# Expert-weight staging widened from two raw buffers to four, the two extra ones placed in the idle input tile

A Trainium2 kernel in raw Bass, reviewed for correctness before it was run.

## The reference

~~~python
import numpy as np
import jax
import jax.numpy as jnp
def _softmax(x, axis=-1):
    return jax.nn.softmax(x, axis=axis)
def _gelu(x):
    return jax.nn.gelu(x, approximate=True)
def _silu(x):
    return jax.nn.silu(x)
def _sigmoid(x):
    return jax.nn.sigmoid(x)
def _layernorm(x, axis=-1, eps=1e-05):
    m = jnp.mean(x, axis=axis, keepdims=True)
    v = jnp.var(x, axis=axis, keepdims=True)
    return (x - m) / jnp.sqrt(v + eps)
def _scatter_add(tgt, idx, src, axis=0):
    return tgt.at[idx].add(src)
def _segment_sum(src, seg, n):
    return jax.ops.segment_sum(src, seg, n)
kernel_name = 'mk_xattn_seq_d1_seqx_r8_4beb77'
def setup_inputs(seed: int=0):
    np.random.seed(seed)
    _w = jnp.asarray
    def _rec_inputs():
        import jax
        import jax.numpy as jnp
        _rk = jax.random.key(seed)
        x = -0.0002928 + 1 * jax.random.normal(jax.random.fold_in(_rk, 1), (16, 64, 128), jnp.float32)
        _lenS = 64 - jax.random.randint(jax.random.fold_in(_rk, 7), (16,), 0, max(1, 64 // 4) + 1, jnp.int32)
        _lenS2 = 64 - jax.random.randint(jax.random.fold_in(_rk, 8), (16,), 0, max(1, 64 // 4) + 1, jnp.int32)
        _ctx_1024P = jax.random.normal(jax.random.fold_in(_rk, 11), (16, 16, 128), jnp.float32)
        _ctx_1024c = jax.random.dirichlet(jax.random.fold_in(_rk, 511), 0.3 * jnp.ones((16,), jnp.float32), (16, 64))
        _ctx_1024t = jnp.einsum('bsk,bkd->bsd', _ctx_1024c, _ctx_1024P)
        _ctx_1024t = _ctx_1024t * jax.lax.rsqrt(jnp.mean(jnp.square(_ctx_1024t)) + 1e-12) * 0.953939
        ctx_1024 = -1.39393e-06 + 0.999914 * (_ctx_1024t + 0.3 * jax.random.normal(jax.random.fold_in(_rk, 611), (16, 64, 128), jnp.float32))
        return (x, ctx_1024)
    x, ctx_1024 = _rec_inputs()
    def _L0_xattn_setup():
        import jax, jax.numpy as jnp
        import numpy as np
        B, S, SE, D, H, FF, E, K = (2, 256, 256, 128, 16, 512, 8, 2)
        HD = D // H
        def _layernorm(x, g, b):
            m = x.mean(-1, keepdims=True)
            v = ((x - m) ** 2).mean(-1, keepdims=True)
            return (x - m) / jnp.sqrt(v + 1e-05) * g + b
        def _attn(q_in, k_in, v_in, wq, bq, wk, bk, wv, bv, wo, bo, causal):
            Bq, Sq, Dm = q_in.shape
            Sk = k_in.shape[1]
            Q = (q_in @ wq + bq).reshape(Bq, Sq, H, HD)
            Kp = (k_in @ wk + bk).reshape(Bq, Sk, H, HD)
            V = (v_in @ wv + bv).reshape(Bq, Sk, H, HD)
            scores = jnp.einsum('bqhd,bkhd->bhqk', Q, Kp) / jnp.sqrt(jnp.float32(HD))
            if causal:
                mask = jnp.tril(jnp.ones((Sq, Sk), bool))
                scores = jnp.where(mask, scores, -jnp.inf)
            a = jax.nn.softmax(scores, axis=-1)
            o = jnp.einsum('bhqk,bkhd->bqhd', a, V).reshape(Bq, Sq, Dm)
            return o @ wo + bo
        def _moe(x, rw, rb, w1, b1, w2, b2):
            T = x.shape[0] * x.shape[1]
            xf = x.reshape(T, D)
            router_weights = jax.nn.softmax(xf @ rw + rb, axis=-1)
            topw, topi = jax.lax.top_k(router_weights, K)
            topw = jax.nn.softmax(topw, axis=-1)
            combine = jnp.zeros((T, E), xf.dtype).at[jnp.arange(T)[:, None], topi].add(topw)
            h = jax.nn.gelu(jnp.einsum('td,edf->etf', xf, w1) + b1[:, None, :], approximate=False)
            eo = jnp.einsum('etf,efd->etd', h, w2) + b2[:, None, :]
            out = jnp.einsum('etd,te->td', eo, combine)
            return out.reshape(x.shape)
        key = jax.random.key(seed)
        ks = jax.random.split(key, 32)
        w = lambda k, shape: jax.random.normal(k, shape, jnp.float32) * 0.02
        inp = {'x': jax.random.normal(ks[0], (B, S, D), jnp.float32), 'encoder_output': jax.random.normal(ks[1], (B, SE, D), jnp.float32), 'sa_wq': w(ks[2], (D, D)), 'sa_bq': jnp.zeros((D,), jnp.float32), 'sa_wk': w(ks[3], (D, D)), 'sa_bk': jnp.zeros((D,), jnp.float32), 'sa_wv': w(ks[4], (D, D)), 'sa_bv': jnp.zeros((D,), jnp.float32), 'sa_wo': w(ks[5], (D, D)), 'sa_bo': jnp.zeros((D,), jnp.float32), 'ca_wq': w(ks[6], (D, D)), 'ca_bq': jnp.zeros((D,), jnp.float32), 'ca_wk': w(ks[7], (D, D)), 'ca_bk': jnp.zeros((D,), jnp.float32), 'ca_wv': w(ks[8], (D, D)), 'ca_bv': jnp.zeros((D,), jnp.float32), 'ca_wo': w(ks[9], (D, D)), 'ca_bo': jnp.zeros((D,), jnp.float32), 'ln1_g': jnp.ones((D,), jnp.float32), 'ln1_b': jnp.zeros((D,), jnp.float32), 'ln2_g': jnp.ones((D,), jnp.float32), 'ln2_b': jnp.zeros((D,), jnp.float32), 'ln3_g': jnp.ones((D,), jnp.float32), 'ln3_b': jnp.zeros((D,), jnp.float32), 'router_w': w(ks[10], (D, E)), 'router_b': jnp.zeros((E,), jnp.float32), 'e_w1': w(ks[11], (E, D, FF)), 'e_b1': jnp.zeros((E, FF), jnp.float32), 'e_w2': w(ks[12], (E, FF, D)), 'e_b2': jnp.zeros((E, D), jnp.float32)}
        return inp
    _L0_xattn_all = _L0_xattn_setup()
    _L0_xattn_in = {k: v for k, v in _L0_xattn_all.items() if k in ('sa_wq', 'sa_bq', 'sa_wk', 'sa_bk', 'sa_wv', 'sa_bv', 'sa_wo', 'sa_bo', 'ca_wq', 'ca_bq', 'ca_wk', 'ca_bk', 'ca_wv', 'ca_bv', 'ca_wo', 'ca_bo', 'ln1_g', 'ln1_b', 'ln2_g', 'ln2_b', 'ln3_g', 'ln3_b', 'router_w', 'router_b', 'e_w1', 'e_b1', 'e_w2', 'e_b2')}
    del _L0_xattn_all
    return {'x': x, 'ctx_1024': ctx_1024, 'L0_xattn_sa_wq': _L0_xattn_in['sa_wq'], 'L0_xattn_sa_bq': _L0_xattn_in['sa_bq'], 'L0_xattn_sa_wk': _L0_xattn_in['sa_wk'], 'L0_xattn_sa_bk': _L0_xattn_in['sa_bk'], 'L0_xattn_sa_wv': _L0_xattn_in['sa_wv'], 'L0_xattn_sa_bv': _L0_xattn_in['sa_bv'], 'L0_xattn_sa_wo': _L0_xattn_in['sa_wo'], 'L0_xattn_sa_bo': _L0_xattn_in['sa_bo'], 'L0_xattn_ca_wq': _L0_xattn_in['ca_wq'], 'L0_xattn_ca_bq': _L0_xattn_in['ca_bq'], 'L0_xattn_ca_wk': _L0_xattn_in['ca_wk'], 'L0_xattn_ca_bk': _L0_xattn_in['ca_bk'], 'L0_xattn_ca_wv': _L0_xattn_in['ca_wv'], 'L0_xattn_ca_bv': _L0_xattn_in['ca_bv'], 'L0_xattn_ca_wo': _L0_xattn_in['ca_wo'], 'L0_xattn_ca_bo': _L0_xattn_in['ca_bo'], 'L0_xattn_ln1_g': _L0_xattn_in['ln1_g'], 'L0_xattn_ln1_b': _L0_xattn_in['ln1_b'], 'L0_xattn_ln2_g': _L0_xattn_in['ln2_g'], 'L0_xattn_ln2_b': _L0_xattn_in['ln2_b'], 'L0_xattn_ln3_g': _L0_xattn_in['ln3_g'], 'L0_xattn_ln3_b': _L0_xattn_in['ln3_b'], 'L0_xattn_router_w': _L0_xattn_in['router_w'], 'L0_xattn_router_b': _L0_xattn_in['router_b'], 'L0_xattn_e_w1': _L0_xattn_in['e_w1'], 'L0_xattn_e_b1': _L0_xattn_in['e_b1'], 'L0_xattn_e_w2': _L0_xattn_in['e_w2'], 'L0_xattn_e_b2': _L0_xattn_in['e_b2']}
def reference(x, ctx_1024, L0_xattn_sa_wq, L0_xattn_sa_bq, L0_xattn_sa_wk, L0_xattn_sa_bk, L0_xattn_sa_wv, L0_xattn_sa_bv, L0_xattn_sa_wo, L0_xattn_sa_bo, L0_xattn_ca_wq, L0_xattn_ca_bq, L0_xattn_ca_wk, L0_xattn_ca_bk, L0_xattn_ca_wv, L0_xattn_ca_bv, L0_xattn_ca_wo, L0_xattn_ca_bo, L0_xattn_ln1_g, L0_xattn_ln1_b, L0_xattn_ln2_g, L0_xattn_ln2_b, L0_xattn_ln3_g, L0_xattn_ln3_b, L0_xattn_router_w, L0_xattn_router_b, L0_xattn_e_w1, L0_xattn_e_b1, L0_xattn_e_w2, L0_xattn_e_b2):
    import jax
    import jax.numpy as jnp
    def _L0_xattn_ref(x, encoder_output, sa_wq, sa_bq, sa_wk, sa_bk, sa_wv, sa_bv, sa_wo, sa_bo, ca_wq, ca_bq, ca_wk, ca_bk, ca_wv, ca_bv, ca_wo, ca_bo, ln1_g, ln1_b, ln2_g, ln2_b, ln3_g, ln3_b, router_w, router_b, e_w1, e_b1, e_w2, e_b2):
        import jax, jax.numpy as jnp
        import numpy as np
        B, S, SE, D, H, FF, E, K = (2, 256, 256, 128, 16, 512, 8, 2)
        HD = D // H
        def _layernorm(x, g, b):
            m = x.mean(-1, keepdims=True)
            v = ((x - m) ** 2).mean(-1, keepdims=True)
            return (x - m) / jnp.sqrt(v + 1e-05) * g + b
        def _attn(q_in, k_in, v_in, wq, bq, wk, bk, wv, bv, wo, bo, causal):
            Bq, Sq, Dm = q_in.shape
            Sk = k_in.shape[1]
            Q = (q_in @ wq + bq).reshape(Bq, Sq, H, HD)
            Kp = (k_in @ wk + bk).reshape(Bq, Sk, H, HD)
            V = (v_in @ wv + bv).reshape(Bq, Sk, H, HD)
            scores = jnp.einsum('bqhd,bkhd->bhqk', Q, Kp) / jnp.sqrt(jnp.float32(HD))
            if causal:
                mask = jnp.tril(jnp.ones((Sq, Sk), bool))
                scores = jnp.where(mask, scores, -jnp.inf)
            a = jax.nn.softmax(scores, axis=-1)
            o = jnp.einsum('bhqk,bkhd->bqhd', a, V).reshape(Bq, Sq, Dm)
            return o @ wo + bo
        def _moe(x, rw, rb, w1, b1, w2, b2):
            T = x.shape[0] * x.shape[1]
            xf = x.reshape(T, D)
            router_weights = jax.nn.softmax(xf @ rw + rb, axis=-1)
            topw, topi = jax.lax.top_k(router_weights, K)
            topw = jax.nn.softmax(topw, axis=-1)
            combine = jnp.zeros((T, E), xf.dtype).at[jnp.arange(T)[:, None], topi].add(topw)
            h = jax.nn.gelu(jnp.einsum('td,edf->etf', xf, w1) + b1[:, None, :], approximate=False)
            eo = jnp.einsum('etf,efd->etd', h, w2) + b2[:, None, :]
            out = jnp.einsum('etd,te->td', eo, combine)
            return out.reshape(x.shape)
        x = _layernorm(x + _attn(x, x, x, sa_wq, sa_bq, sa_wk, sa_bk, sa_wv, sa_bv, sa_wo, sa_bo, True), ln1_g, ln1_b)
        x = _layernorm(x + _attn(x, encoder_output, encoder_output, ca_wq, ca_bq, ca_wk, ca_bk, ca_wv, ca_bv, ca_wo, ca_bo, False), ln2_g, ln2_b)
        x = _layernorm(x + _moe(x, router_w, router_b, e_w1, e_b1, e_w2, e_b2), ln3_g, ln3_b)
        return x
    x = _L0_xattn_ref(x, ctx_1024, L0_xattn_sa_wq, L0_xattn_sa_bq, L0_xattn_sa_wk, L0_xattn_sa_bk, L0_xattn_sa_wv, L0_xattn_sa_bv, L0_xattn_sa_wo, L0_xattn_sa_bo, L0_xattn_ca_wq, L0_xattn_ca_bq, L0_xattn_ca_wk, L0_xattn_ca_bk, L0_xattn_ca_wv, L0_xattn_ca_bv, L0_xattn_ca_wo, L0_xattn_ca_bo, L0_xattn_ln1_g, L0_xattn_ln1_b, L0_xattn_ln2_g, L0_xattn_ln2_b, L0_xattn_ln3_g, L0_xattn_ln3_b, L0_xattn_router_w, L0_xattn_router_b, L0_xattn_e_w1, L0_xattn_e_b1, L0_xattn_e_w2, L0_xattn_e_b2)
    return x
_drawn_inputs = setup_inputs
def setup_inputs(seed=0):
    import zlib
    import numpy as np
    out = dict(_drawn_inputs(seed))
    spreads = {'L0_xattn_sa_bq': (0.0, 0.8),
     'L0_xattn_sa_bk': (0.0, 2.0),
     'L0_xattn_sa_bv': (0.0, 0.1),
     'L0_xattn_sa_bo': (0.0, 0.1),
     'L0_xattn_ca_bq': (0.0, 2.0),
     'L0_xattn_ca_bk': (0.0, 2.0),
     'L0_xattn_ca_bv': (0.0, 0.311),
     'L0_xattn_ca_bo': (0.0, 0.1),
     'L0_xattn_ln1_g': (1.0, 0.2),
     'L0_xattn_ln1_b': (0.0, 0.1),
     'L0_xattn_ln2_g': (1.0, 0.2),
     'L0_xattn_ln2_b': (0.0, 0.1),
     'L0_xattn_ln3_g': (1.0, 0.2),
     'L0_xattn_ln3_b': (0.0, 0.1),
     'L0_xattn_router_b': (0.0, 0.1),
     'L0_xattn_e_b1': (0.0, 0.517),
     'L0_xattn_e_b2': (0.0, 0.1)}
    factors = {'L0_xattn_sa_wq': 8.0,
     'L0_xattn_sa_wk': 8.0,
     'L0_xattn_sa_wv': 3.289,
     'L0_xattn_ca_wq': 8.0,
     'L0_xattn_ca_wk': 8.0}
    for name, (base, spread) in spreads.items():
        noise = np.random.default_rng([zlib.crc32(name.encode()), seed]).standard_normal(out[name].shape)
        drawn = base * np.exp(spread * noise) if base else spread * noise
        out[name] = jnp.asarray(drawn.astype(out[name].dtype))
    for name, factor in factors.items():
        out[name] = (out[name] * factor).astype(out[name].dtype)
    return out
~~~

## The kernel before

This version passed the check below.

Parts that the change does not touch are left out, as marked.

~~~python
from contextlib import ExitStack
import concourse.bass as bass
from concourse import mybir
F32 = mybir.dt.float32
F32R = mybir.dt.float32r
BF16 = mybir.dt.bfloat16
ALU = mybir.AluOpType
ACT = mybir.ActivationFunctionType
AX = mybir.AxisListType
P = 128
D = 128
SEQ = 64
HEADS = 16
HD = D // HEADS
EPS = 1e-5
MASKED = -1e30
def build_decoder_layer(nc, x, ctx, sa, ca, ln, router_w, router_b, w1, b1, w2, b2, out):
    NSEQ = x.shape[0]
    TILES = NSEQ * SEQ // P
    UNITS = 2 * TILES
    E, _, FF = w1.shape
    FC = FF // P
    CH = 512
    CHUNKS = TILES * P // CH
    TPC = CH // P
    STEPS = CHUNKS * E
    SCALE = float(HD) ** -0.5
    HP = HEADS // 2
    SW = HEADS * SEQ
    SETW = 2 * TPC * SW
    x_tok = x.rearrange("(t b) s d -> (b s) t d", b=2)
    ctx_tok = ctx.rearrange("(t b) s d -> (b s) t d", b=2)
    out_tok = out.rearrange("(t b) s d -> (b s) t d", b=2)
    w1_v = w1.rearrange("e d f -> d e f")
    w2_v = w2.rearrange("e (k p) d -> p e k d", p=P)
    att = [sa, ca]
    with ExitStack() as stack:
        def sb(name, shape, dt=F32):
            return stack.enter_context(nc.sbuf_tensor(name, shape, dt))
        def ps(name, shape):
            return stack.enter_context(nc.psum_tensor(name, shape, F32))
        def sem(name):
            return stack.enter_context(nc.semaphore(name))
# ... lines 44 to 46 left out
        dve_ps = ps("dve_ps", [P, 512])
        LOGITS = 256
        x_sb = sb("x_sb", [P, TILES, D])
        keysT = sb("keysT", [P, 2, NSEQ, SEQ])
        VW = 4 * HD + 2
        vals = sb("vals", [P, 2, TILES, HP, VW])
        wqkvo = {(a, n): sb(f"w{n}{a}", [D, D]) for a in range(2) for n in "qkvo"}
        NB1 = E * FC
        bias_rows = sb("bias_rows", [NB1 + E, D])
        bias_cols = sb("bias_cols", [P, NB1 + E])
        col = {n: sb(f"col_{n}", [D, 1]) for n in ["bq0", "bk0", "bq1", "bk1", "g0", "b0", "g1", "b1"]}
        bc = {n: sb(f"bc_{n}", [P, D]) for n in ["bv0", "bv1", "bo0", "bo1", "g0", "b0", "g2", "b2"]}
        rb_bc = sb("rb_bc", [P, E])
        rw_sb = sb("rw_sb", [D, E])
        select = sb("select", [2 * E, E, P], F32R)
        ident = sb("ident", [P, P])
        ident_bf = sb("ident_bf", [P, P], BF16)
        mask_bf = sb("mask_bf", [P, 512], BF16)
        own_head = sb("own_head", [P, HEADS])
        neg_half = sb("neg_half", [P, TILES])
        rank = sb("rank", [P, E])
        w1_raw = sb("w1_raw", [D, 2, FF])
        w1_hi = sb("w1_hi", [D, E, FF], F32R)
        w1_lo = sb("w1_lo", [D, E, FF], F32R)
        y2T_hi = sb("y2T_hi", [P, TILES * P], F32R)
        y2T_lo = sb("y2T_lo", [P, TILES * P], F32R)
        qT = sb("qT", [P, 2, P])
        top = sb("top", [P, 2, HEADS])
        probs = sb("probs", [P, 2, SW])
        probsT = sb("probsT", [P, 2, SW])
        weighed = sb("weighed", [P, 2, 512])
        rsum = sb("rsum", [P, 2, HEADS])
        mixed = sb("mixed", [P, 2, D])
        mixedT = sb("mixedT", [P, 2, P])
        summed = sb("summed", [P, 2, D])
        stats = sb("stats", [P, 2, 6])
        mv = sb("mv", [P, 2, 2])
        veps = sb("veps", [P, 2])
        rstd = sb("rstd", [P, 2])
        xn = sb("xn", [P, 2, D])
        gx = sb("gx", [P, D])
        res = sb("res", [P, 2, TILES, D])
        ctx_sb = sb("ctx_sb", [P, TILES, D])
        yT = sb("yT", [P, 2, TILES * P])
        r_one = sb("r_one", [P, 8, TILES])
        gate = sb("gate", [P, TILES, E])
        gate_parts = sb("gate_parts", [P, TILES, 2, E], F32R)
        early = ExitStack()
        def early_sb(name, shape):
            return early.enter_context(nc.sbuf_tensor(name, shape, F32))
        spread = early_sb("spread", [P, 2, SETW])
        keys_bd = spread[:].rearrange("p s (b h k) -> p s b h k", h=HEADS, k=SEQ)
        srcT = early_sb("srcT", [P, 2, TILES * P])
        early.close()
        w2_hi, w2_lo = (sb(n, [P, E, FC, D], F32R) for n in ("w2_hi", "w2_lo"))
        h_hi, h_lo = (sb(n, [P, 2 * FC, CH], F32R) for n in ("h_hi", "h_lo"))
        gate_rows = sb("gate_rows", [2 * E, TILES * P], F32R)
        h_raw = probs[:].rearrange("p s (n t) -> p (s n) t", t=CH)
        acc = probsT[:, 0]
        term = probsT[:, 1].rearrange("p (n t) -> p n t", n=2)
        gate_all = yT[:, 0].rearrange("p (n t) -> p n t", n=2)[:, :, 0:CH]
        r_buf = vals[:, 0].rearrange("p t h v -> p (t h v)")[:, 0:9 * TILES * E].rearrange(
            "p (n t e) -> p n t e", n=9, t=TILES)
        normed = weighed[:].rearrange("p c (t d) -> p (c t) d", d=D)
        y3 = x_sb
        st3 = sb("st3", [P, TILES, 6])
        mv3 = sb("mv3", [P, TILES, 2])
        ve3 = sb("ve3", [P, TILES])
        rstd3 = sb("rstd3", [P, TILES])
        src_in = [[sem(f"src_in{a}{i}") for i in range(2)] for a in range(2)]
        w_in = {k: sem(f"w_in_{k[1]}{k[0]}") for k in wqkvo}
        col_in = {k: sem(f"col_in_{k}") for k in col if k[0:2] in ("bq", "bk")}
        bv_in = [sem(f"bv_in{a}") for a in range(2)]
        lnp_in, bo0_in, bias_in, small_in, bias_done = (
            sem("lnp_in"), sem("bo0_in"), sem("bias_in"), sem("small_in"), sem("bias_done"))
        biasT_ready = sem("biasT_ready")
        keys_in = [sem(f"keys_in{s}") for s in range(4)]
        w1_in = [sem(f"w1_in{e}") for e in range(E)]
        w2_in = [sem(f"w2_in{e}") for e in range(E)]
        zeroed, vals_zeroed = sem("zeroed"), [sem(f"vals_zeroed{a}") for a in range(2)]
        consts = sem("consts")
        pro_ready, pro_act, pro_dve = sem("pro_ready"), sem("pro_act"), sem("pro_dve")
        spread_act, spread_dve = sem("spread_act"), sem("spread_dve")
        q_ready, q_used = sem("q_ready"), sem("q_used")
        scores_ready, max_ready, shifted = sem("scores_ready"), sem("max_ready"), sem("shifted")
        probs_ready, probsT_ready, probsT_copied = sem("probs_ready"), sem("probsT_ready"), sem("probsT_copied")
        pv_ready, weighed_ready, weighedT_ready = sem("pv_ready"), sem("weighed_ready"), sem("weighedT_ready")
# ... lines 134 to 137 left out
        xn_ready, xnT_ready, yT_ready = sem("xn_ready"), sem("xnT_ready"), sem("yT_ready")
        res0_ready, gx_ready, res_ready = sem("res0_ready"), sem("gx_ready"), sem("res_ready")
        w1_hi_ready, w1_lo_ready = sem("w1_hi_ready"), sem("w1_lo_ready")
        y2T_hi_ready, y2T_lo_ready = sem("y2T_hi_ready"), sem("y2T_lo_ready")
        logits_ready, logits_used, rchain, r_exp_in, r_exp = sem("logits_ready"), sem("logits_used"), sem("rchain"), sem("r_exp_in"), sem("r_exp")
        gate_parts_ready = sem("gate_parts_ready")
        gateT_ready, gate_rows_ready, gate_all_ready = sem("gateT_ready"), sem("gate_rows_ready"), sem("gate_all_ready")
        w2_hi_ready, w2_lo_ready, h_hi_ready, h_lo_ready = (
            sem("w2_hi_ready"), sem("w2_lo_ready"), sem("h_hi_ready"), sem("h_lo_ready"))
        gate_cast, select_ready, term_ready, accT_ready, accT_used = sem("gate_cast"), sem("select_ready"), sem("term_ready"), sem("accT_ready"), sem("accT_used")
        up_ready, gelu_ready, down_ready, acc_ready = sem("up_ready"), sem("gelu_ready"), sem("down_ready"), sem("acc_ready")
# ... lines 149 to 155 left out
        OPENING = [n for n, o in enumerate(side) if o[4] is None]
        def side_bank(n):
            if side[n][4] is not None:
                return scores_ps[:, (side[n][4] + 1) % 2, 0, :]
            return scores_ps[:, n // 2, n % 2, :] if n < 4 else probsT_ps[:, n - 4, :]
        def read_count(n):
            who = side[n][3]
            return (pro_act if who == "act" else pro_dve), sum(o[3] == who for o in side[:n + 1])
        def product(what, a, part):
            return next(n for n, o in enumerate(side) if o[:3] == (what, a, part))
        def side_of(rnd):
            return next((n for n, o in enumerate(side) if o[4] == rnd), None)
        B1_ROUND = TILES + 4
        ACT_HEADS = 6
        FIRST_SPREAD = [slice(0, 2), slice(2, 2 * TPC)]
        PARTS = [(c * TPC, TPC) for c in range(CHUNKS - 1)] + [(TILES - TPC, TPC // 2), (TILES - TPC // 2, TPC // 2)]
        LATE = len(PARTS) - 1
        def summed_bank(p):
            return probsT_ps[:, (E - 1) % 2, :] if p < LATE - 1 else scores_ps[:, 0, p - LATE + 1, :]
        cast_bank = [dve_ps, act_ps]
        def up_bank(n):
            return scores_ps[:, n % 2, n % FC // 2, :]
        EXP1_STEP, EXP2_STEP, ROWS_STEP = 2, 3, E - 2
        block = stack.enter_context(nc.Block())
        @block.sync
        def _(sp):
            half = TILES // 2
            def column(n, v):
                return sp.dma_start(col[n][:], v.rearrange("(d a) -> d a", a=1))
            def load_w(a, n):
                sp.dma_start(wqkvo[a, n][:], att[a]["w" + n]).then_inc(w_in[a, n], 16)
            def load_src(a, i):
                dst, src = ((x_sb, x_tok), (ctx_sb, ctx_tok))[a]
                sp.dma_start(dst[:, i * half:(i + 1) * half, :], src[:, i * half:(i + 1) * half, :]).then_inc(src_in[a][i], 16)
            load_src(0, 0)
            load_w(0, "k")
            load_src(0, 1)
            column("bk0", sa["bk"]).then_inc(col_in["bk0"], 16)
            load_w(0, "q")
            column("bq0", sa["bq"]).then_inc(col_in["bq0"], 16)
            load_w(0, "v")
            sp.dma_start(bc["bv0"][:], sa["bv"].partition_broadcast(P)).then_inc(bv_in[0], 16)
            load_w(0, "o")
            sp.dma_start(bc["bo0"][:], sa["bo"].partition_broadcast(P)).then_inc(bo0_in, 16)
            def load_w1(e):
                if e >= 2:
                    sp.wait_ge(w1_lo_ready, e - 1)
                sp.dma_start(w1_raw[:, e % 2, :], w1_v[:, e, :]).then_inc(w1_in[e], 16)
            def spread_keys(s):
                a, part = s // 2, s % 2
                sem_, v = read_count(product("K", a, part))
                sp.wait_ge(sem_, v)
                sp.wait_ge(zeroed, 1)
                if s >= 2:
                    sp.wait_ge(scores_ready, (s - 1) * TPC)
                for h in range(HEADS):
                    r = slice(h * HD, (h + 1) * HD)
                    sp.dma_start(keys_bd[r, s % 2, :, h, :], keysT[r, a, part * 8:part * 8 + 8, :]).then_inc(keys_in[s], 16)
            for n in range(2):
                column(f"g{n}", ln[n][0]).then_inc(lnp_in, 16)
                column(f"b{n}", ln[n][1]).then_inc(lnp_in, 16)
                if n == 0:
                    sp.dma_start(bc["g0"][:], ln[0][0].partition_broadcast(P)).then_inc(lnp_in, 16)
                    sp.dma_start(bc["b0"][:], ln[0][1].partition_broadcast(P)).then_inc(lnp_in, 16)
            sp.dma_start(bc["bo1"][:], ca["bo"].partition_broadcast(P)).then_inc(lnp_in, 16)
            load_src(1, 0)
            load_src(1, 1)
            load_w(1, "k")
            column("bk1", ca["bk"]).then_inc(col_in["bk1"], 16)
            load_w1(0)
            load_w1(1)
            load_w(1, "v")
            sp.dma_start(bc["bv1"][:], ca["bv"].partition_broadcast(P)).then_inc(bv_in[1], 16)
            load_w(1, "q")
            column("bq1", ca["bq"]).then_inc(col_in["bq1"], 16)
            load_w(1, "o")
            spread_keys(1)
            load_w1(2)
            load_w1(3)
            spread_keys(2)
            load_w1(4)
            load_w1(5)
            load_w1(6)
            load_w1(7)
            spread_keys(3)
            for e in range(E):
                if e < 2:
                    sp.wait_ge(w1_lo_ready, E - 1 + e)
                else:
                    sp.wait_ge(w2_lo_ready, e - 1)
                sp.dma_start(w1_raw[:, e % 2, :].rearrange("p (k d) -> p k d", d=D), w2_v[:, e, :, :]).then_inc(w2_in[e], 16)
            for p, (i, n) in enumerate(PARTS):
                sp.wait_ge(y_ready[p], 1)
                sp.dma_start(out_tok[:, i:i + n, :], y3[:, i:i + n, :]).then_inc(stored, 16)
            sp.wait_ge(stored, 16 * len(PARTS))
        @block.scalar
        def _(act):
            def side_read(n):
                what, a, part, who, _ = side[n]
                if who != "act":
                    return
                act.wait_ge(pro_ready, n + 1)
                if what == "T":
                    nc.scalar.copy(srcT[:, a, part * 512:part * 512 + 512], side_bank(n)).then_inc(pro_act, 1)
                else:
                    act.wait_ge(col_in[f"bk{a}"], 16)
                    nc.scalar.activation(
                        keysT[:, a, part * 8:part * 8 + 8, :], side_bank(n).rearrange("p (b k) -> p b k", k=SEQ),
                        ACT.Identity, bias=col[f"bk{a}"][:]).then_inc(pro_act, 1)
            def q_copy(u):
                a = u // TILES
                act.wait_ge(q_ready, u + 1)
# ... lines 268 to 282 left out
            def mixedT_copy(t):
                u = t - 3
                if 0 <= u < UNITS:
                    act.wait_ge(mixedT_ready, u + 1)
                    if u >= 2:
                        act.wait_ge(proj_ready, u - 1)
                    nc.scalar.copy(mixedT[:, u % 2, :], act_ps[:, 0:P]).then_inc(mixedT_used, 1)
            def yT_copy(t):
                u = t - 4
                if u >= 0:
                    n, tile = u // TILES, u % TILES
                    act.wait_ge(xnT_ready, u + 1)
                    if u == 0:
                        act.wait_ge(lnp_in, 16 * 7)
                    nc.scalar.activation(yT[:, n, tile * P:(tile + 1) * P], act_ps[:, 0:P], ACT.Identity,
                                         bias=col[f"b{n}"][:], scale=col[f"g{n}"][:]).then_inc(yT_ready, 1)
            def weighed_copy(t):
                u = t - 2
                if 0 <= u < UNITS:
                    act.wait_ge(pv_ready, u + 1)
                    if u >= 2:
                        act.wait_ge(weighedT_ready, u - 1)
                    elif u == 0:
                        act.wait_ge(select_ready, 1)
                    nc.scalar.copy(weighed[:, u % 2, :], scores_ps[:, (t + 1) % 2, 1, :]).then_inc(weighed_ready, 1)
            def queries(t):
                if t + 1 < UNITS:
                    q_copy(t + 1)
                if t == B1_ROUND:
                    act.wait_ge(biasT_ready, 1)
                    nc.scalar.copy(bias_cols[:], act_ps[:, 128:128 + NB1 + E]).then_inc(bias_done, 1)
            def probsT_copy(t):
                u = t - 1
                if 0 <= u < UNITS:
                    if u >= 2:
                        act.wait_ge(pv_ready, u - 1)
                    for half in range(2):
                        act.wait_ge(probsT_ready, 2 * u + half + 1)
                        nc.scalar.copy(probsT[:, u % 2, half * 512:half * 512 + 512],
                                       probsT_ps[:, half, :]).then_inc(probsT_copied, 1)
            def side_stage(t):
                if side_of(t) is not None:
                    side_read(side_of(t))
            def exponentials(t):
                if t < UNITS:
                    act.wait_ge(shifted, t + 1)
                    nc.scalar.activation(probs[:, t % 2, :], probs[:, t % 2, :], ACT.Exp,
                                         scale=SCALE).then_inc(probs_ready, 1)
            def w1_leading(t):
                e = t - 2
                if 0 <= e < E:
                    act.wait_ge(w1_in[e], 16)
                    nc.scalar.copy(w1_hi[:, e, :], w1_raw[:, e % 2, :]).then_inc(w1_hi_ready, 1)
                if 3 * TPC <= t < UNITS:
                    w2_leading(t - 3 * TPC)
            def w2_leading(e):
                act.wait_ge(w2_in[e], 16)
                act.wait_ge(scores_ready, 3 * TPC)
                nc.scalar.copy(w2_hi[:, e].rearrange("p k d -> p (k d)"), w1_raw[:, e % 2, :]).then_inc(w2_hi_ready, 1)
            for t in range(UNITS):
                mixedT_copy(t)
                yT_copy(t)
                side_stage(t)
                weighed_copy(t)
                queries(t)
                probsT_copy(t)
                exponentials(t)
                w1_leading(t)
            def router_exp(c, i):
                tiles = slice(c * TPC, (c + 1) * TPC)
                act.wait_ge(r_exp_in, 2 * c + i + 1)
                if i == 0:
                    nc.scalar.activation(r_buf[:, 2, tiles], r_buf[:, 1, tiles], ACT.Exp).then_inc(r_exp, 1)
                else:
                    nc.scalar.activation(r_one[:, 4, tiles], r_one[:, 3, tiles], ACT.Exp).then_inc(r_exp, 1)
            def leading(n):
                act.wait_ge(gelu_ready, n + 1)
                if n >= 2 * FC:
                    act.wait_ge(down_ready, n // FC - 1)
                nc.scalar.copy(h_hi[:, n % (2 * FC), :], h_raw[:, n % 4, :]).then_inc(h_hi_ready, 1)
            def gelu(n):
                act.wait_ge(up_ready, n + 1)
# ... lines 365 to 371 left out
            def gate_copy(g):
                act.wait_ge(gate_cast, g + 1)
                if g >= 2:
                    act.wait_ge(term_ready, g - 1)
                nc.scalar.copy(gate_all[:, g % 2, :], cast_bank[g % 2][:, :]).then_inc(gate_all_ready, 1)
            def rows_copy(c):
                act.wait_ge(gateT_ready, c + 1)
                nc.scalar.copy(gate_rows[:, c * CH:(c + 1) * CH], cast_bank[0][0:2 * E, :]).then_inc(gate_rows_ready, 1)
            mixedT_copy(UNITS)
            router_exp(0, 0)
# ... lines 382 to 416 left out
        def _(pe):
            src_sb = [x_sb, ctx_sb]
            def side_product(n):
                what, a, part, who, rnd = side[n]
                bank = side_bank(n)
                if what == "T":
                    pe.wait_ge(src_in[a][part], 16)
                    for j in range(4):
                        mm = nc.tensor.transpose(bank[:, j * P:(j + 1) * P], src_sb[a][:, part * 4 + j, :], ident[:])
                elif what == "K":
                    s, v = read_count(product("T", a, part))
                    pe.wait_ge(s, v)
                    pe.wait_ge(w_in[a, "k"], 16)
                    mm = nc.tensor.matmul(bank, wqkvo[a, "k"][:], srcT[:, a, part * 512:part * 512 + 512],
                                          start=True, stop=True)
                else:
                    s, v = read_count(product("T", a, part // 2))
                    pe.wait_ge(s, v)
# ... lines 435 to 442 left out
            def q_product(u):
                a, tile = u // TILES, u % TILES
                pe.wait_ge(w_in[a, "q"], 16)
                if a == 0:
                    rhs = srcT[:, 0, tile * P:(tile + 1) * P]
                    if tile % TPC == 0:
                        s, v = read_count(product("T", 0, tile // TPC))
                        pe.wait_ge(s, v)
                else:
                    pe.wait_ge(yT_ready, tile + 1)
                    rhs = yT[:, 0, tile * P:(tile + 1) * P]
                nc.tensor.matmul(act_ps[:, 0:P], wqkvo[a, "q"][:], rhs, start=True, stop=True).then_inc(q_ready, 1)
            pe.wait_ge(consts, 2)
# ... lines 456 to 461 left out
            def scores(t, half):
                if t >= UNITS:
                    return
                slot = t % 2
                a, s = t // TILES, t // TPC
                if half == 0:
                    pe.wait_ge(q_used, t + 1)
                    if s == 0:
                        pe.wait_ge(spread_act, ACT_HEADS * min(t + 1, 2))
                        pe.wait_ge(spread_dve, (HEADS - ACT_HEADS) * min(t + 1, 2))
                    else:
                        pe.wait_ge(keys_in[s], 16 * HEADS)
                    if t < 2:
                        for n in OPENING[2 * t:2 * t + 2]:
                            pe.wait_ge(*read_count(n))
                    else:
                        pe.wait_ge(shifted, t - 1)
                        if t >= 3:
# ... lines 480 to 485 left out
                for b in range(2):
                    mm = nc.tensor.matmul(
                        o[b * SEQ:(b + 1) * SEQ, :], qT[:, slot, b * SEQ:(b + 1) * SEQ],
                        keys_bd[:, s % 2, 2 * (t % TPC) + b, half * HP:(half + 1) * HP, :],
                        start=(a == 1), stop=True, skip_group_check=True)
                if half == 1:
# ... lines 492 to 521 left out
            def weigh(t):
                v, other = t - 2, (t + 1) % 2
                if 0 <= v < UNITS:
                    a, tile = v // TILES, v % TILES
                    pe.wait_ge(probsT_copied, 2 * v + 2)
                    pe.wait_ge(pro_dve, read_count(product("V", a, tile // 2))[1])
                    pe.wait_ge(shifted, min(t, UNITS))
                    for hp in range(HP):
# ... lines 530 to 560 left out
            def logits(t):
                u = t - 4
                if u >= TILES:
                    tile = u % TILES
                    if u == TILES:
                        pe.wait_ge(small_in, 16 * 4)
                        pe.wait_ge(bias_done, 1)
                    pe.wait_ge(yT_ready, u + 1 if t < UNITS else UNITS)
                    if t + 1 < UNITS:
                        pe.wait_ge(q_used, t + 2)
# ... lines 571 to 595 left out
            def up(n):
                c, e, k = n // FC // E, n // FC % E, n % FC
                pe.wait_ge(w1_lo_ready, e + 1)
                pe.wait_ge(y2T_lo_ready, (c + 1) * TPC)
                if n < 2:
                    pe.wait_ge(shifted, UNITS - 1 + n)
# ... lines 602 to 608 left out
                nc.tensor.matmul(up_bank(n), w1_hi[:, e, f], y2T_lo[:, tok], start=False, stop=False)
                nc.tensor.matmul(up_bank(n), w1_lo[:, e, f], y2T_hi[:, tok], start=False, stop=True).then_inc(up_ready, 1)
            def down(g):
                e = g % E
                pe.wait_ge(w2_lo_ready, e + 1)
                if g >= 2:
                    pe.wait_ge(term_ready, g - 1)
# ... lines 616 to 629 left out
            def cast_gate(g):
# ... lines 631 to 636 left out
                if g >= 2:
                    pe.wait_ge(gate_all_ready, g - 1)
                pe.wait_ge(gate_rows_ready, 1 if g < ROWS_STEP else CHUNKS)
                nc.tensor.matmul(cast_bank[g % 2][:, :], select[:, e, :], gate_rows[:, c * CH:(c + 1) * CH],
                                 start=True, stop=True).then_inc(gate_cast, 1)
# ... lines 642 to 701 left out
        def _(dve):
# ... lines 703 to 734 left out
            def residual(t):
                w = t - 3
                if 0 <= w < UNITS:
                    n, tile = w // TILES, w % TILES
                    dve.wait_ge(proj_ready, w + 1)
                    if w == 0:
                        dve.wait_ge(res0_ready, 1)
                    if n == 1:
                        dve.wait_ge(res_ready, tile + 1)
                    nc.vector.tensor_tensor(summed[:, w % 2, :], dve_ps[:, 0:D], res[:, n, tile, :],
                                            ALU.add).then_inc(summed_ready, 1)
# ... lines 746 to 818 left out
            def router_logits(c):
# ... lines 820 to 823 left out
                nc.vector.tensor_tensor(lg, act_ps[:, first:first + TPC * E].rearrange("p (t e) -> p t e", e=E),
                                        rb_bc[:].unsqueeze(1).broadcast_to((P, TPC, E)), ALU.add).then_inc(logits_used, 1)
                dve.wait_ge(logits_used, c + 1)
                link(nc.vector.tensor_reduce(lmax, lg, AX.X, ALU.max))
                nc.vector.tensor_tensor(sh, lg, over_experts(lmax), ALU.subtract).then_inc(r_exp_in, 1)
            def router_picks(c):
# ... lines 830 to 840 left out
                def flat(v):
                    return v.rearrange("p t e -> p (t e)")
                pick(pr, m1, pick1)
                link(nc.vector.scalar_tensor_tensor(flat(left), flat(pick1), -2.0, flat(pr), ALU.mult, ALU.add))
# ... lines 845 to 847 left out
            def router_gates(c):
                lg, sh, ex, pr, key, pick1, left, pick2, tmp, lmax, lsum, m1, dif, e21, den, gate1, gate2 = router_views(c)
                t = slice(c * TPC, (c + 1) * TPC)
                dve.wait_ge(r_exp, 2 * c + 2)
                link(nc.vector.tensor_scalar(den, e21, 1.0, None, ALU.add))
# ... lines 853 to 866 left out
            def add_expert(g):
                c, e = g // E, g % E
                dve.wait_ge(gate_all_ready, g + 1)
                halves = 2 if g == STEPS - 1 else 1
                if e > 0:
                    dve.wait_ge(acc_ready, g)
                for half in range(halves):
# ... lines 874 to 880 left out
                    dve.wait_ge(term_ready, g + half + 1)
                    nc.vector.tensor_tensor(acc[:, tok], term[:, g % 2, t], (yT[:, 1] if e == 0 else acc)[:, tok],
                                            ALU.add).then_inc(acc_ready, 1)
            l3 = [0]
# ... lines 885 to 887 left out
            def statistics(p):
# ... lines 889 to 901 left out
                nc.vector.tensor_scalar(ve3[:, i0:i0 + n], mv3[:, i0:i0 + n, 1], EPS, None, ALU.add).then_inc(ve3_ready, 1)
                return z
            def center(p, z):
                i0, n = PARTS[p]
                for j in range(n):
                    link3(nc.vector.scalar_tensor_tensor(normed[:, i0 + j, :], z[:, j, :], mv3[:, i0 + j, 0:1], bc["g2"][:],
                                                         ALU.subtract, ALU.mult))
                return l3[0]
            def finish(p, centered):
                i0, n = PARTS[p]
# ... lines 912 to 955 left out
            finish(2, centered[1])
        @block.gpsimd
        def _(pool):
            gc = [0]
            def link(ins):
                gc[0] += 1
                ins.then_inc(chain_g, 1)
                pool.wait_ge(chain_g, gc[0])
            link(nc.gpsimd.memset(own_head[:], 1.0))
            link(nc.gpsimd.affine_select(out=own_head[:], in_=own_head[:], compare_op=ALU.is_ge, fill=0.0, base=0,
                                         pattern=[[-HD, HEADS]], channel_multiplier=1))
            nc.gpsimd.affine_select(out=own_head[:], in_=own_head[:], compare_op=ALU.is_ge, fill=0.0, base=HD - 1,
                                    pattern=[[HD, HEADS]], channel_multiplier=-1).then_inc(consts, 1)
            pool.wait_ge(consts, 1)
            link(nc.gpsimd.memset(ident[:], 0.0))
            nc.gpsimd.affine_select(out=ident[:], in_=ident[:], compare_op=ALU.not_equal, fill=1.0, base=0,
                                    pattern=[[-1, P]], channel_multiplier=1).then_inc(consts, 1)
            pool.wait_ge(consts, 2)
            nc.gpsimd.tensor_copy(ident_bf[:], ident[:]).then_inc(consts, 1)
            pool.wait_ge(consts, 3)
            link(nc.gpsimd.memset(mask_bf[:], 0.0))
            for b in range(2):
                m = mask_bf[b * SEQ:(b + 1) * SEQ, :].rearrange("p (h k) -> p h k", k=SEQ)
                ins = nc.gpsimd.affine_select(out=m, in_=m, compare_op=ALU.is_ge, fill=MASKED, base=0,
                                              pattern=[[0, HP], [-1, SEQ]], channel_multiplier=1)
                if b == 0:
                    link(ins)
            ins.then_inc(consts, 1)
            pool.wait_ge(consts, 4)
            nc.gpsimd.memset(spread[:, 1, :], 0.0).then_inc(zeroed, 1)
            pool.dma_start(bias_rows[0:NB1, :], b1.rearrange("e (k f) -> (e k) f", f=P)).then_inc(bias_in, 16)
            pool.dma_start(bias_rows[NB1:NB1 + E, :], b2).then_inc(bias_in, 16)
            pool.dma_start(bc["g2"][:], ln[2][0].partition_broadcast(P)).then_inc(small_in, 16)
            pool.dma_start(bc["b2"][:], ln[2][1].partition_broadcast(P)).then_inc(small_in, 16)
            pool.dma_start(rb_bc[:], router_b.partition_broadcast(P)).then_inc(small_in, 16)
            pool.dma_start(rw_sb[:], router_w).then_inc(small_in, 16)
            nc.gpsimd.memset(neg_half[:], -0.5).then_inc(consts, 1)
            pool.wait_ge(src_in[0][0], 16)
            pool.wait_ge(src_in[0][1], 16)
            pool.wait_ge(bo0_in, 16)
            nc.gpsimd.tensor_tensor(res[:, 0], x_sb[:], bc["bo0"][:].unsqueeze(1).broadcast_to((P, TILES, D)),
                                    ALU.add).then_inc(res0_ready, 1)
            for e in range(E):
                link(nc.gpsimd.memset(rank[:, e:e + 1], float(E - e)))
            blank = weighed[0:2 * E, :, :].rearrange("p c (e m) -> p (c e) m", m=P)
            link(nc.gpsimd.memset(blank, 0.0))
            link(nc.gpsimd.affine_select(out=blank, in_=blank, compare_op=ALU.not_equal, fill=1.0, base=0,
                                         pattern=[[-1, E], [0, P]], channel_multiplier=1))
            nc.gpsimd.affine_select(out=select[:], in_=blank, compare_op=ALU.not_equal, fill=1.0, base=-E,
                                    pattern=[[-1, E], [0, P]], channel_multiplier=1).then_inc(select_ready, 1)
            pool.wait_ge(lnp_in, 16 * 7)
            link(nc.gpsimd.tensor_tensor(bc["bo1"][:], bc["b0"][:], bc["bo1"][:], ALU.add))
            pool.wait_ge(consts, 5)
            def w2_remainder(e):
                pool.wait_ge(w2_hi_ready, e + 1)
                nc.gpsimd.tensor_tensor(w2_lo[:, e].rearrange("p k d -> p (k d)"), w1_raw[:, e % 2, :],
                                        w2_hi[:, e].bitcast(F32).rearrange("p k d -> p (k d)"),
                                        ALU.subtract).then_inc(w2_lo_ready, 1)
            nc.gpsimd.memset(vals[:, 1].rearrange("p t h v -> p (t h v)"), 0.0).then_inc(vals_zeroed[1], 1)
            pool.wait_ge(vals_zeroed[1], 1)
            for par in range(2):
                nc.gpsimd.memset(vals[par * SEQ:(par + 1) * SEQ, 1, :, :, 4 * HD + par], 1.0).then_inc(vals_zeroed[1], 1)
                pool.wait_ge(vals_zeroed[1], par + 2)
            for u in range(UNITS):
                n, tile = u // TILES, u % TILES
                pool.wait_ge(veps_ready, u + 1)
                nc.gpsimd.tensor_tensor(rstd[:, u % 2:u % 2 + 1], veps[:, u % 2:u % 2 + 1], neg_half[:, 0:1],
                                        ALU.pow).then_inc(rstd_ready, 1)
                if n == 0:
                    pool.wait_ge(xn_ready, u + 1)
                    nc.gpsimd.tensor_tensor(gx[:], xn[:, u % 2, :], bc["g0"][:], ALU.mult).then_inc(gx_ready, 1)
                    pool.wait_ge(gx_ready, u + 1)
                    nc.gpsimd.tensor_tensor(res[:, 1, tile, :], gx[:], bc["bo1"][:], ALU.add).then_inc(res_ready, 1)
                    pool.wait_ge(w1_hi_ready, tile + 1)
                    nc.gpsimd.tensor_tensor(w1_lo[:, tile, :], w1_raw[:, tile % 2, :], w1_hi[:, tile, :].bitcast(F32),
                                            ALU.subtract).then_inc(w1_lo_ready, 1)
                else:
                    pool.wait_ge(yT_ready, u + 1)
                    c = slice(tile * P, (tile + 1) * P)
                    nc.gpsimd.tensor_copy(y2T_hi[:, c], yT[:, 1, c]).then_inc(y2T_hi_ready, 1)
                    pool.wait_ge(y2T_hi_ready, tile + 1)
                    nc.gpsimd.tensor_tensor(y2T_lo[:, c], yT[:, 1, c], y2T_hi[:, c].bitcast(F32),
                                            ALU.subtract).then_inc(y2T_lo_ready, 1)
                    if 0 < tile < TPC:
                        w2_remainder(tile - 1)
            for e in range(TPC - 1, E):
                w2_remainder(e)
            def deviation(p):
                i0, n = PARTS[p]
                pool.wait_ge(ve3_ready, p + 1)
                nc.gpsimd.tensor_tensor(rstd3[:, i0:i0 + n], ve3[:, i0:i0 + n], neg_half[:, 0:n],
                                        ALU.pow).then_inc(rstd3_ready, 1)
            for p in range(len(PARTS)):
                deviation(p)
_NAMES = ["x", "ctx_1024"] + [
    "L0_xattn_" + n for n in (
        "sa_wq sa_bq sa_wk sa_bk sa_wv sa_bv sa_wo sa_bo ca_wq ca_bq ca_wk ca_bk ca_wv ca_bv ca_wo ca_bo "
        "ln1_g ln1_b ln2_g ln2_b ln3_g ln3_b router_w router_b e_w1 e_b1 e_w2 e_b2").split()]
def kernel(**inputs):
# ... lines 1055 to 1059 left out
    for name in _NAMES:
        a = np.ascontiguousarray(inputs[name])
        arrays[f"in_{name}"] = a
        ap[name.replace("L0_xattn_", "")] = nc.dram_tensor(
            f"in_{name}", a.shape, mybir.dt.from_np(a.dtype), kind="ExternalInput").ap()
    shape = inputs["x"].shape
    out = nc.dram_tensor("out_0", shape, F32, kind="ExternalOutput").ap()
# ... lines 1067 to 1070 left out
    r = run_bass_kernel_spmd(nc, [arrays], core_ids=[0])
    return r.results[0]["out_0"]
~~~

## The change

The raw w1 and w2 weights of the eight experts used to pass through two staging slots, so each load waited for a slot that had only just been drained. The new version numbers all sixteen loads in one sequence and rotates them through four slots. Two slots are the old buffer, now `raw_sb`. The other two are the halves of `x_sb`, which is idle between the first residual and the final output, so loads run further ahead at no SBUF cost.

~~~diff
--- before.py
+++ after.py
@@ -64,9 +64,9 @@
         mask_bf = sb("mask_bf", [P, 512], BF16)
         own_head = sb("own_head", [P, HEADS])
         neg_half = sb("neg_half", [P, TILES])
         rank = sb("rank", [P, E])
-        w1_raw = sb("w1_raw", [D, 2, FF])
+        raw_sb = sb("raw_sb", [D, 2, FF])
         w1_hi = sb("w1_hi", [D, E, FF], F32R)
         w1_lo = sb("w1_lo", [D, E, FF], F32R)
         y2T_hi = sb("y2T_hi", [P, TILES * P], F32R)
         y2T_lo = sb("y2T_lo", [P, TILES * P], F32R)
@@ -108,8 +108,11 @@
         r_buf = vals[:, 0].rearrange("p t h v -> p (t h v)")[:, 0:9 * TILES * E].rearrange(
             "p (n t e) -> p n t e", n=9, t=TILES)
         normed = weighed[:].rearrange("p c (t d) -> p (c t) d", d=D)
         y3 = x_sb
+        RAW = 4
+        def raw(i):
+            return raw_sb[:, i % 2, :] if i % RAW < 2 else x_sb[:, i % 2 * TPC:(i % 2 + 1) * TPC, :].rearrange("p t d -> p (t d)")
         st3 = sb("st3", [P, TILES, 6])
         mv3 = sb("mv3", [P, TILES, 2])
         ve3 = sb("ve3", [P, TILES])
         rstd3 = sb("rstd3", [P, TILES])
@@ -196,12 +199,19 @@
             load_w(0, "v")
             sp.dma_start(bc["bv0"][:], sa["bv"].partition_broadcast(P)).then_inc(bv_in[0], 16)
             load_w(0, "o")
             sp.dma_start(bc["bo0"][:], sa["bo"].partition_broadcast(P)).then_inc(bo0_in, 16)
-            def load_w1(e):
-                if e >= 2:
-                    sp.wait_ge(w1_lo_ready, e - 1)
-                sp.dma_start(w1_raw[:, e % 2, :], w1_v[:, e, :]).then_inc(w1_in[e], 16)
+            def load_expert(i):
+                if i in (2, 3):
+                    sp.wait_ge(res0_ready, 1)
+                elif i >= RAW + E:
+                    sp.wait_ge(w2_lo_ready, i - RAW - E + 1)
+                elif i >= RAW:
+                    sp.wait_ge(w1_lo_ready, i - RAW + 1)
+                if i < E:
+                    sp.dma_start(raw(i), w1_v[:, i, :]).then_inc(w1_in[i], 16)
+                else:
+                    sp.dma_start(raw(i).rearrange("p (k d) -> p k d", d=D), w2_v[:, i - E, :, :]).then_inc(w2_in[i - E], 16)
             def spread_keys(s):
                 a, part = s // 2, s % 2
                 sem_, v = read_count(product("K", a, part))
                 sp.wait_ge(sem_, v)
@@ -221,30 +231,26 @@
             load_src(1, 0)
             load_src(1, 1)
             load_w(1, "k")
             column("bk1", ca["bk"]).then_inc(col_in["bk1"], 16)
-            load_w1(0)
-            load_w1(1)
+            load_expert(0)
+            load_expert(1)
             load_w(1, "v")
             sp.dma_start(bc["bv1"][:], ca["bv"].partition_broadcast(P)).then_inc(bv_in[1], 16)
             load_w(1, "q")
             column("bq1", ca["bq"]).then_inc(col_in["bq1"], 16)
             load_w(1, "o")
             spread_keys(1)
-            load_w1(2)
-            load_w1(3)
+            load_expert(2)
+            load_expert(3)
+            load_expert(4)
             spread_keys(2)
-            load_w1(4)
-            load_w1(5)
-            load_w1(6)
-            load_w1(7)
+            load_expert(5)
+            load_expert(6)
+            load_expert(7)
             spread_keys(3)
             for e in range(E):
-                if e < 2:
-                    sp.wait_ge(w1_lo_ready, E - 1 + e)
-                else:
-                    sp.wait_ge(w2_lo_ready, e - 1)
-                sp.dma_start(w1_raw[:, e % 2, :].rearrange("p (k d) -> p k d", d=D), w2_v[:, e, :, :]).then_inc(w2_in[e], 16)
+                load_expert(E + e)
             for p, (i, n) in enumerate(PARTS):
                 sp.wait_ge(y_ready[p], 1)
                 sp.dma_start(out_tok[:, i:i + n, :], y3[:, i:i + n, :]).then_inc(stored, 16)
             sp.wait_ge(stored, 16 * len(PARTS))
@@ -331,15 +337,15 @@
             def w1_leading(t):
                 e = t - 2
                 if 0 <= e < E:
                     act.wait_ge(w1_in[e], 16)
-                    nc.scalar.copy(w1_hi[:, e, :], w1_raw[:, e % 2, :]).then_inc(w1_hi_ready, 1)
+                    nc.scalar.copy(w1_hi[:, e, :], raw(e)).then_inc(w1_hi_ready, 1)
                 if 3 * TPC <= t < UNITS:
                     w2_leading(t - 3 * TPC)
             def w2_leading(e):
                 act.wait_ge(w2_in[e], 16)
                 act.wait_ge(scores_ready, 3 * TPC)
-                nc.scalar.copy(w2_hi[:, e].rearrange("p k d -> p (k d)"), w1_raw[:, e % 2, :]).then_inc(w2_hi_ready, 1)
+                nc.scalar.copy(w2_hi[:, e].rearrange("p k d -> p (k d)"), raw(E + e)).then_inc(w2_hi_ready, 1)
             for t in range(UNITS):
                 mixedT_copy(t)
                 yT_copy(t)
                 side_stage(t)
@@ -1007,9 +1013,9 @@
             link(nc.gpsimd.tensor_tensor(bc["bo1"][:], bc["b0"][:], bc["bo1"][:], ALU.add))
             pool.wait_ge(consts, 5)
             def w2_remainder(e):
                 pool.wait_ge(w2_hi_ready, e + 1)
-                nc.gpsimd.tensor_tensor(w2_lo[:, e].rearrange("p k d -> p (k d)"), w1_raw[:, e % 2, :],
+                nc.gpsimd.tensor_tensor(w2_lo[:, e].rearrange("p k d -> p (k d)"), raw(E + e),
                                         w2_hi[:, e].bitcast(F32).rearrange("p k d -> p (k d)"),
                                         ALU.subtract).then_inc(w2_lo_ready, 1)
             nc.gpsimd.memset(vals[:, 1].rearrange("p t h v -> p (t h v)"), 0.0).then_inc(vals_zeroed[1], 1)
             pool.wait_ge(vals_zeroed[1], 1)
@@ -1026,9 +1032,9 @@
                     nc.gpsimd.tensor_tensor(gx[:], xn[:, u % 2, :], bc["g0"][:], ALU.mult).then_inc(gx_ready, 1)
                     pool.wait_ge(gx_ready, u + 1)
                     nc.gpsimd.tensor_tensor(res[:, 1, tile, :], gx[:], bc["bo1"][:], ALU.add).then_inc(res_ready, 1)
                     pool.wait_ge(w1_hi_ready, tile + 1)
-                    nc.gpsimd.tensor_tensor(w1_lo[:, tile, :], w1_raw[:, tile % 2, :], w1_hi[:, tile, :].bitcast(F32),
+                    nc.gpsimd.tensor_tensor(w1_lo[:, tile, :], raw(tile), w1_hi[:, tile, :].bitcast(F32),
                                             ALU.subtract).then_inc(w1_lo_ready, 1)
                 else:
                     pool.wait_ge(yT_ready, u + 1)
                     c = slice(tile * P, (tile + 1) * P)
~~~

## The check

The check is the build for the chip, then a run in the instruction-level simulator with its race detector on. The run must end, and the outputs must be finite and agree with the reference within bounds. The ways it can end:

A. it passes
B. a data race: two accesses to the same memory (SBUF, PSUM or DRAM) that nothing orders, a PSUM bank conflict among them
C. a semaphore race: a wait that different increments can meet, or an increment or clear that is not ordered with a wait and can change what the wait sees
D. deadlock or hang: instructions wait on each other for ever, whether the build finds the cycle, the simulator stops, or the run times out
E. NaN or inf turns up in an output or on the way
F. wrong values: finite, but they differ from the reference by more than the check allows
G. a read of memory that was never written or still holds another tile's data, or an access out of bounds
H. the build refuses the kernel: no space, an operand or instruction that the hardware rules do not allow, or a check of the builder such as low-precision accumulation
I. the chip stops the program with an error

## The review, before the run

Sizes: TILES = 8, TPC = 4, E = 8, FF = 512, UNITS = 16, RAW = 4. Half of `x_sb` is `TPC * D` = 512 floats per partition, exactly one raw slot. `i % 2 * TPC` gives tiles 0..3 for even `i` and 4..7 for odd `i`. The flattened view is contiguous, so the later `"p (k d) -> p k d"` split is legal. No SBUF is added.

**Slot reuse, load by load.**
- Loads 0 and 1 go to fresh `raw_sb` slots.
- Loads 4..11 wait for `w1_lo_ready >= i - 3`, that is 1..8. This is the consumption of load `i - 4`, for i = 8..11 as well, where w2 replaces w1 4..7.
- Loads 12..15 wait for `w2_lo_ready >= i - 11`, that is 1..4. This is the consumption of w2 0..3, the loads `i - 4`.
- Each slot has two readers, ACT for the leading part and Pool for the remainder. Pool waits for `w1_hi_ready` or `w2_hi_ready` first, so the Pool count covers both.
- The readers use `raw(e)`, `raw(tile)` and `raw(E + e)`, the same numbering as the loads.

**First overwrite of `x_sb` (loads 2 and 3).**
- Its old readers are Pool's `res[:, 0]` sum and the PE transposes.
- `sp.wait_ge(res0_ready, 1)` covers Pool, which itself waited for both `src_in` halves, so the input DMAs are covered too.
- That wait says nothing of PE, so this place deserves the least trust.
- PE is covered by program order on SP. `spread_keys(1)` comes first and waits for the read of product K(0,1). K(0,1) waits for the copy of T(0,1), and T(0,0) lies earlier in PE's stream.
- Query products and later side products do not use `x_sb`. The residual uses `res`.

**Last reuse, `y3 = x_sb`.**
- Loads 10, 11, 14 and 15 put w2 experts 2, 3, 6 and 7 in `x_sb`, and DVE later writes the result there.
- Part 0 needs the finished accumulator of chunk 0. That includes `down(7)`, which waits for `w2_lo_ready >= 8`.
- Pool has then read `raw(15)`, and `raw(14)` before it, and ACT read each earlier still.
- The parts of chunk 1 come later. The output DMA waits for `y_ready`.

**Progress of SP.**
- `res0_ready` needs only inputs and `bo0`, both queued earlier.
- Before `spread_keys(2)`, SP now needs `w1_lo_ready >= 1`; it used to need 2. Unit 0 reaches that with the first key set and w1 0.
- Before `spread_keys(3)` it needs 4 instead of 6.
- ACT takes w1 `e` in round `e + 2`. Round 7 needs load 5, behind `spread_keys(2)`. The old order already needed that spread by round 6.
- w2 0..3 need `w1_lo_ready` 5..8, reached by units 4..7. ACT asks for them in rounds 12..15, after the residual of unit 7 in round 10. w2 4..7 need remainders 0..3, all available without those loads.
- Every new wait is no later than the one it replaces, so no cycle appears.

**Dropped orderings.** The weaker waits remove edges from Pool to ACT through `w1_in` and `w2_in`. The `w1_hi` and `w2_hi` destinations are distinct per expert. The overlay of `w2_hi` on `spread` keeps its own `scores_ready >= 3 * TPC`, and `w2_lo` follows through `w2_hi_ready`. No visible code relied on the removed edges.

**Semaphores.** Each `w1_in[e]` and `w2_in[e]` receives a single DMA's 16. `w1_lo_ready` and `w2_lo_ready` are raised only by Pool, eight times each. `res0_ready` is raised once.

**Numerics, dtypes, PSUM.** The split into leading part and remainder is unchanged, and all raw views are F32. PSUM use is untouched. Every visible `w1_raw` is renamed. What remains is the lines left out: a stray use of the old name, or another reader of `x_sb`.

A 90%, B 4%, C 1%, D 2%, E 0.5%, F 1%, G 0.5%, H 1%, I 0%

Forecast: A

## The result

The version passed the check.

## Why

Sixteen loads rotate through four slots, two of them inside `x_sb`. Two things have to be checked: that the wait before load `i` implies that every reader of load `i - 4` has finished, and that the first and last neighbours of `x_sb` are ordered too.

**Rotation.** For `i` = 4..11 the wait is `sp.wait_ge(w1_lo_ready, i - RAW + 1)`, values 1..8. For `i` = 12..15 it is `w2_lo_ready`, values 1..4. Each value is the remainder of load `i - 4`. Pool computes that remainder only after `w1_hi_ready` or `w2_hi_ready`, so ACT's read of the slot lies behind the same count. One less in either wait would let the DMA write a slot that Pool may still be reading.

**Branch order.** The test `i >= RAW + E` comes before `i >= RAW`. With the two swapped, load 12 would wait for `w1_lo_ready` 9. That count stops at 8, so SP would stand still.

**First write into `x_sb`.** Load 2 covers tiles 0..3 and load 3 covers tiles 4..7. `sp.wait_ge(res0_ready, 1)` orders them after Pool's `res[:, 0]` sum, which had waited for both input DMAs. Without this line the printed code shows nothing that would do so: the `zeroed` wait in `spread_keys(1)` refers to an earlier Pool instruction, and where K(0,1) is read depends on the `side` list, so the residual's input could race.

PE's transposes are covered less directly. `spread_keys(1)` precedes load 2 on SP and waits until product K(0,1) has been read. PE issued K(0,1) only after the copy of T(0,1). T(0,0), which reads tiles 0..3, must come before that on PE. Its place depends on the `side` list, which is not printed, but the passing run with the race detector agrees with it.

**Last write into `x_sb`.** Loads 10, 11, 14 and 15 land there before `y3` reuses the memory. A finished chunk 0 needs the last expert's `pe.wait_ge(w2_lo_ready, e + 1)`, value 8. By then Pool has read load 15 and all earlier ones.

**No new cycle.** `res0_ready` replaces `w1_lo_ready` 1 and 2 for loads 2 and 3, and Pool raises it before its unit loop. Later w1 loads wait for `i - 3` where they waited for `i - 1`. w2 experts 0 and 1 wait for 5 and 6 in place of 7 and 8. Experts 2 and 3 wait for `w1_lo_ready` 7 and 8, which Pool raises before the first `w2_lo_ready`. Experts 4..7 wait for 1..4 in place of 3..6. Load 4 now stands before `spread_keys(2)`, but it needs only `w1_lo_ready` 1, and the old load 3 already demanded 2 there.

**Addresses.** Loads and readers share one function. Because 8 is a multiple of 4, `raw(E + e)` and `raw(e)` name the same slot, so w2 starts again at slot 0.

No run with one of these waits removed is shown; the broken variants above are not run. The evidence also does not show whether the change saves time.

## On a chip

No chip run is shown, so real DMA landing times and any gain in speed stay open. Each of `w1_in[e]` and `w2_in[e]` counts a single DMA and is awaited at the full 16, which the Trainium skill, page "DMA: Bandwidth & Descriptors", gives as the point where all data has landed.

## The review in hindsight

The forecast was right. The deciding step was to treat the two ends of the borrowed buffer apart from the rotation. For the start, the review saw that `res0_ready` "says nothing of PE" and then closed that gap through `spread_keys(1)` and product K(0,1). For the end, it went from `y3` back to `w2_lo_ready >= 8`.

The rotation was counted out in full: 1..8 for loads 4..11 and 1..4 for loads 12..15, each matched to load `i - 4`.

One sentence was left thin. "Every new wait is no later than the one it replaces" holds, but two of its cases compare different semaphores: `res0_ready` against `w1_lo_ready`, and `w1_lo_ready` 7 and 8 against `w2_lo_ready` 1 and 2. Both rest on Pool's program order, in which the `res[:, 0]` sum precedes the unit loop and the n == 0 units precede every `w2_remainder`. The review did not state that order; it argued these waits directly, from what `res0_ready` needs and from units 4..7 reaching `w1_lo_ready` 5..8.

## What to carry to other kernels

When a staging ring is widened, check that the wait before each load names the consumption of the load one ring length earlier, and that its last reader also waits for every other reader, or that the load itself waits for the others too.
When slots are borrowed from an idle buffer, list all of that buffer's earlier readers and writers and its next writer by engine; one semaphore from one reader does not by itself cover another engine, so check what else orders that engine: a wait made by that reader, or program order with a second wait.
When a wait changes to a different semaphore, compare the two in the order in which their raising engine executes before ruling out a deadlock.
